# A change to a kernel

A Trainium2 kernel in Tile. Each change is traced through the code before it is run; then its result is given, and at the end why.

## The inputs

From the reference program:

~~~python
kernel_name = 'mk_cond_resid_d2_seqx_r4_6ac99e'
_drawn_inputs = setup_inputs
def setup_inputs(seed: int=0):
    np.random.seed(seed)
    _w = jnp.asarray
    def _rec_inputs():
        import jax
        import jax.numpy as jnp
        _rk = jax.random.key(seed)
        x = -0.000125 + 0.9999 * jax.random.normal(jax.random.fold_in(_rk, 1), (16, 256, 256), jnp.float32)
        _lenS = 256 - jax.random.randint(jax.random.fold_in(_rk, 7), (16,), 0, max(1, 256 // 4) + 1, jnp.int32)
        _lenS2 = 256 - jax.random.randint(jax.random.fold_in(_rk, 8), (16,), 0, max(1, 256 // 4) + 1, jnp.int32)
        cond_1024 = jax.random.uniform(jax.random.fold_in(_rk, 11), (16, 256), jnp.float32, 0.0, 0.999927)
        return (x, cond_1024)
    x, cond_1024 = _rec_inputs()
    def _L0_cond_setup():
        import jax, jax.numpy as jnp
        import numpy as np
        DT = 0.001
        key = jax.random.key(seed)
        k1, k2 = jax.random.split(key)
        inputs = jax.random.normal(k1, (16, 512, 256), dtype=jnp.float32)
        initial_state = jax.random.uniform(k2, (16, 256), dtype=jnp.float32)
        return {'inputs': inputs, 'initial_state': initial_state}
    _L0_cond_all = _L0_cond_setup()
    _L0_cond_in = {k: v for k, v in _L0_cond_all.items() if k in ()}
    del _L0_cond_all
    def _L1_cond_setup():
        import jax, jax.numpy as jnp
        import numpy as np
        D, HS, HE, E, K = (256, 512, 256, 8, 2)
        B, T = (4, 256)
        N_SHARED = 1
        key = jax.random.key(seed)
        ks = jax.random.split(key, 9)
        g = lambda k, shape, s: jax.random.normal(k, shape, jnp.float32) * s
        return {'x': g(ks[0], (B, T, D), 1.0), 't_emb': g(ks[1], (B, D), 1.0), 'router_W': g(ks[2], (2 * D, E), 0.01), 'router_bias': jnp.zeros((E,), jnp.float32), 'w1': g(ks[3], (D, HS), 0.02), 'w3': g(ks[4], (D, HS), 0.02), 'w2': g(ks[5], (HS, D), 0.02), 'W1e': g(ks[6], (E, D, HE), 0.02), 'W2e': g(ks[7], (E, HE, D), 0.02)}
    _L1_cond_all = _L1_cond_setup()
    _L1_cond_in = {k: v for k, v in _L1_cond_all.items() if k in ('router_W', 'router_bias', 'w1', 'w3', 'w2', 'W1e', 'W2e')}
    del _L1_cond_all
    return {'x': x, 'cond_1024': cond_1024, 'L1_cond_router_W': _L1_cond_in['router_W'], 'L1_cond_router_bias': _L1_cond_in['router_bias'], 'L1_cond_w1': _L1_cond_in['w1'], 'L1_cond_w3': _L1_cond_in['w3'], 'L1_cond_w2': _L1_cond_in['w2'], 'L1_cond_W1e': _L1_cond_in['W1e'], 'L1_cond_W2e': _L1_cond_in['W2e']}
def setup_inputs(seed=0):
    import zlib
    import numpy as np
    out = dict(_drawn_inputs(seed))
    spreads = {'L1_cond_router_bias': (0.0, 0.646)}
    factors = {'L1_cond_router_W': 5.024, 'L1_cond_W1e': 4.891, 'L1_cond_W2e': 4.037}
    for name, (base, spread) in spreads.items():
        noise = np.random.default_rng([zlib.crc32(name.encode()), seed]).standard_normal(out[name].shape)
        drawn = base * np.exp(spread * noise) if base else spread * noise
        out[name] = jnp.asarray(drawn.astype(out[name].dtype))
    for name, factor in factors.items():
        out[name] = (out[name] * factor).astype(out[name].dtype)
    return out
~~~

## The kernel

This version passes the check below.

~~~python
from contextlib import ExitStack
import numpy as np
import concourse.bass as bass
import concourse.tile as tile
from concourse import mybir
from concourse.bass import ts
from concourse.masks import make_identity
from concourse._compat import with_exitstack
F32 = mybir.dt.float32
I32 = mybir.dt.int32
AF = mybir.ActivationFunctionType
ALU = mybir.AluOpType
AX = mybir.AxisListType
PSUM = bass.MemoryType.PSUM
DRAM = bass.MemoryType.DRAM
DT = 0.001
SPIKE = float(np.float32(1.0) / np.float32(DT))
THIRD = float(np.float32(1.0) / np.float32(3.0))
BIG = 3.0e38
LOWEST = -87.0
P = 128
N = 512
SEG = 16
@with_exitstack
def kernel_body(
    ctx: ExitStack,
    tc: tile.TileContext,
    x: bass.AP,
    cond: bass.AP,
    router_w: bass.AP,
    router_b: bass.AP,
    w1: bass.AP,
    w3: bass.AP,
    w2: bass.AP,
    w1e: bass.AP,
    w2e: bass.AP,
    out: bass.AP,
):
    nc = tc.nc
    B, T, D = x.shape
    HS = w1.shape[1]
    E, _, HE = w1e.shape
    KD = D // P
    KH = HE // P
    KS = HS // P
    NB = N // T
    J = N // P
    NCHUNK = B * T // N
    NSEG = T // SEG
    const = ctx.enter_context(tc.tile_pool(name="const", bufs=1))
    xin = ctx.enter_context(tc.tile_pool(name="xin", bufs=3))
    prep = ctx.enter_context(tc.tile_pool(name="prep", bufs=2))
    tmp = ctx.enter_context(tc.tile_pool(name="tmp", bufs=1))
    rt = ctx.enter_context(tc.tile_pool(name="rt", bufs=2))
    hid = ctx.enter_context(tc.tile_pool(name="hid", bufs=3))
    outp = ctx.enter_context(tc.tile_pool(name="outp", bufs=2))
    dram = ctx.enter_context(tc.tile_pool(name="dram", bufs=2, space=DRAM))
    p_acc = ctx.enter_context(tc.tile_pool(name="p_acc", bufs=1, space=PSUM))
    p_h = ctx.enter_context(tc.tile_pool(name="p_h", bufs=4, space=PSUM))
    p_t = ctx.enter_context(tc.tile_pool(name="p_t", bufs=2, space=PSUM))
    xf = x.rearrange("b t d -> (b t) d")
    of = out.rearrange("b t d -> (b t) d")
    def load_x(i):
        xn = xin.tile([P, J, D], F32, tag="xn", name=f"xn_{i}")
        nc.sync.dma_start(out=xn, in_=xf[ts(i, N), :].rearrange("(j p) d -> p j d", p=P))
        return xn
    xns = {0: load_x(0)}
    cond_n = const.tile([B, D], F32)
    nc.scalar.dma_start(out=cond_n, in_=cond)
    rw = const.tile([P, 2 * KD, E], F32)
    nc.scalar.dma_start(out=rw, in_=router_w.rearrange("(k p) e -> p k e", p=P))
    rb = const.tile([P, E], F32)
    nc.scalar.dma_start(out=rb, in_=router_b.partition_broadcast(P))
    w1_sb = const.tile([P, KD, HS], F32)
    w3_sb = const.tile([P, KD, HS], F32)
    w2_sb = const.tile([P, KS, D], F32)
    nc.sync.dma_start(out=w1_sb, in_=w1.rearrange("(k p) h -> p k h", p=P))
    nc.scalar.dma_start(out=w3_sb, in_=w3.rearrange("(k p) h -> p k h", p=P))
    nc.sync.dma_start(out=w2_sb, in_=w2.rearrange("(s p) d -> p s d", p=P))
    w1e_sb = const.tile([P, E, KD, HE], F32)
    w2e_sb = const.tile([P, E, KH, D], F32)
    half = E // 2
    for g in range(2):
        es = ts(g, half)
        nc.scalar.dma_start(out=w1e_sb[:, es], in_=w1e[es].rearrange("e (k p) h -> p e k h", p=P))
        nc.sync.dma_start(out=w2e_sb[:, es], in_=w2e[es].rearrange("e (k p) d -> p e k d", p=P))
    xns[1] = load_x(1)
    ident = const.tile([P, P], F32)
    make_identity(nc, ident)
    keep = const.tile([P, KD * NB * T], F32)
    nc.gpsimd.memset(keep, 1.0)
    nc.gpsimd.memset(keep.rearrange("p (s q) -> p s q", q=SEG)[:, :, 0:1], 0.0)
    order = const.tile([P, J, E], F32)
    for e in range(E):
        nc.gpsimd.memset(order[:, :, e : e + 1], float(E - e))
    cond_t = const.tile([P, KD, B], F32)
    for k in range(KD):
        pc = p_t.tile([P, B], F32, tag="pt", name=f"pc_{k}")
        nc.tensor.transpose(pc, cond_n[:, ts(k, P)], ident[:B, :B])
        nc.vector.tensor_copy(cond_t[:, k, :], pc)
    rc = const.tile([E, B], F32)
    prc = p_t.tile([E, B], F32, tag="pt", name="prc")
    for k in range(KD):
        nc.tensor.matmul(
            prc, lhsT=rw[:, KD + k, :], rhs=cond_t[:, k, :], start=(k == 0), stop=(k == KD - 1)
        )
    nc.vector.tensor_copy(rc, prc)
    def prepare(i, made):
        xn = xns.pop(i)
        xt = prep.tile([P, KD, N], F32, tag="xt", name=f"xt_{i}")
        for k in range(KD):
            pt = p_t.tile([P, N], F32, tag="pt", name=f"pt_{i}_{k}")
            for j in range(J):
                nc.tensor.transpose(pt[:, ts(j, P)], xn[:, j, ts(k, P)], ident)
            nc.scalar.copy(xt[:, k, :], pt)
        if i + 2 < NCHUNK:
            xns[i + 2] = load_x(i + 2)
        xt2 = xt.rearrange("p k n -> p (k n)")
        G = KD * NB
        yield
        rates = tmp.tile([P, KD * N], F32, tag="rates", name=f"rates_{i}")
        nc.vector.tensor_scalar(rates, xt2, 0.0, DT, ALU.max, ALU.mult)
        seg = tmp.tile([P, KD * N], F32, tag="seg", name=f"seg_{i}")
        nc.vector.tensor_tensor_scan(seg, keep, rates, 0.0, ALU.mult, ALU.add)
        seg_v = seg.rearrange("p (g s q) -> p g s q", g=G, q=SEG)
        tot = tmp.tile([P, G, NSEG], F32, tag="tot", name=f"tot_{i}")
        nc.vector.memset(tot[:, :, 0:1], 0.0)
        nc.vector.tensor_copy(tot[:, :, 1:NSEG], seg_v[:, :, : NSEG - 1, SEG - 1])
        base = tmp.tile([P, G * NSEG], F32, tag="base", name=f"base_{i}")
        nc.vector.tensor_tensor_scan(
            base, keep[:, : G * NSEG], tot.rearrange("p g s -> p (g s)"), 0.0, ALU.mult, ALU.add
        )
        cs = tmp.tile([P, KD * N], F32, tag="cs", name=f"cs_{i}")
        nc.vector.tensor_tensor(
            cs.rearrange("p (s q) -> p s q", q=SEG),
            seg.rearrange("p (s q) -> p s q", q=SEG),
            base[:, :, None].to_broadcast([P, G * NSEG, SEG]),
            ALU.add,
        )
        yield
        c = tmp.tile([P, KD, NB, T + 1], F32, tag="c", name=f"c_{i}")
        cb = cond_t[:, :, ts(i, NB)]
        nc.vector.tensor_copy(c[:, :, :, 0], cb)
        nc.vector.tensor_tensor(
            c[:, :, :, 1:],
            cs.rearrange("p (k b t) -> p k b t", k=KD, b=NB),
            cb[:, :, :, None].to_broadcast([P, KD, NB, T]),
            ALU.add,
        )
        cf = c.rearrange("p k b t -> p (k b t)")
        ri = tmp.tile([P, G * (T + 1)], I32, tag="ri", name=f"ri_{i}")
        nc.vector.tensor_copy(ri, cf)
        up = tmp.tile([P, G * (T + 1)], F32, tag="up", name=f"up_{i}")
        nc.vector.tensor_tensor(up, ri, cf, ALU.is_gt)
        yield
        fl = tmp.tile([P, G, T + 1], F32, tag="fl", name=f"fl_{i}")
        nc.vector.tensor_tensor(fl.rearrange("p g t -> p (g t)"), ri, up, ALU.subtract)
        sp = tmp.tile([P, KD * N], F32, tag="sp", name=f"sp_{i}")
        nc.vector.tensor_tensor(
            sp.rearrange("p (g t) -> p g t", g=G), fl[:, :, 1:], fl[:, :, :T], ALU.subtract
        )
        x1 = prep.tile([P, KD, N], F32, tag="x1", name=f"x1_{i}", bufs=3)
        nc.vector.scalar_tensor_tensor(
            x1.rearrange("p k n -> p (k n)"), sp, SPIKE, xt2, ALU.mult, ALU.add
        )
        made["x1"] = x1
        yield
        pl = p_t.tile([E, N], F32, tag="pt", name=f"pl_{i}")
        for k in range(KD):
            nc.tensor.matmul(
                pl, lhsT=rw[:, k, :], rhs=x1[:, k, :], start=(k == 0), stop=(k == KD - 1)
            )
        lt = rt.tile([E, N], F32, tag="lt", name=f"lt_{i}")
        for b in range(NB):
            bb = i * NB + b
            nc.vector.tensor_scalar(
                lt[:, ts(b, T)], pl[:, ts(b, T)], rc[:, bb : bb + 1], LOWEST, ALU.add, ALU.max
            )
        pn = p_t.tile([P, J, E], F32, tag="pt", name=f"pn_{i}")
        for j in range(J):
            nc.tensor.transpose(pn[:, j, :], lt[:, ts(j, P)], ident[:E, :E])
        yield
        def small(tag, shape=(P, J, E)):
            return rt.tile(list(shape), F32, tag=tag, name=f"{tag}_{i}")
        def wide(a):
            return a[:, :, None].to_broadcast([P, J, E])
        s = small("s")
        nc.scalar.activation(s, pn, AF.Exp, scale=-1.0)
        nc.vector.tensor_scalar(s, s, 1.0, None, ALU.add)
        nc.vector.reciprocal(s, s)
        sel = small("sel")
        nc.vector.tensor_tensor(sel, s, rb[:, None, :].to_broadcast([P, J, E]), ALU.add)
        def first_best(sc, tag):
            best = small(f"best{tag}", (P, J))
            nc.vector.tensor_reduce(best, sc, AX.X, ALU.max)
            key = small(f"key{tag}")
            nc.vector.tensor_tensor(key, sc, wide(best), ALU.is_equal)
            nc.vector.tensor_tensor(key, key, order, ALU.mult)
            nc.vector.tensor_reduce(best, key, AX.X, ALU.max)
            hot = small(f"hot{tag}")
            nc.vector.tensor_tensor(hot, key, wide(best), ALU.is_equal)
            return hot
        hot1 = first_best(sel, "1")
        sel2 = small("sel2")
        nc.vector.scalar_tensor_tensor(sel2, hot1, -BIG, sel, ALU.mult, ALU.add)
        yield
        hot2 = first_best(sel2, "2")
        hot = small("hot")
        nc.vector.tensor_tensor(hot, hot1, hot2, ALU.add)
        picked = small("picked")
        nc.vector.tensor_tensor(picked, s, hot, ALU.mult)
        den = small("den", (P, J))
        nc.vector.tensor_reduce(den, picked, AX.X, ALU.add)
        ok = small("ok", (P, J))
        nc.vector.tensor_scalar(ok, den, 1e-9, None, ALU.is_gt)
        nc.vector.tensor_scalar(den, den, 1e-9, None, ALU.add)
        nc.vector.reciprocal(den, den)
        nc.vector.tensor_tensor(den, den, ok, ALU.mult)
        nc.vector.tensor_scalar(ok, ok, -0.5, 0.5, ALU.mult, ALU.add)
        nc.vector.tensor_tensor(picked, picked, wide(den), ALU.mult)
        nc.vector.tensor_tensor(hot, hot, wide(ok), ALU.mult)
        gates = small("gates")
        nc.vector.tensor_tensor(gates, picked, hot, ALU.add)
        pg = p_t.tile([J * E, P], F32, tag="pt", name=f"pg_{i}")
        nc.tensor.transpose(pg, gates.rearrange("p j e -> p (j e)"), ident)
        gt = rt.tile([J * E, P], F32, tag="gt", name=f"gt_{i}")
        nc.vector.tensor_copy(gt, pg)
        gd = dram.tile([J * E, P], F32, tag="gd", name=f"gd_{i}")
        nc.sync.dma_start(out=gd, in_=gt)
        gb = prep.tile([P, J, E, P], F32, tag="gb", name=f"gb_{i}")
        nc.sync.dma_start(
            out=gb.rearrange("p j e n -> p (j e n)"),
            in_=gd.rearrange("r n -> (r n)").partition_broadcast(P),
        )
        made["gates"] = gb
        yield
    def shared_hidden(i, x1, u):
        ht = hid.tile([P, 2, N], F32, tag="ht", name=f"hs_{i}_{u}")
        for q in range(2):
            cols = ts(2 * u + q, P)
            ps = []
            for w in (w1_sb, w3_sb):
                ph = p_h.tile([P, N], F32, tag="ph", name=f"ph_{i}_{u}_{q}_{len(ps)}")
                for k in range(KD):
                    nc.tensor.matmul(
                        ph, lhsT=w[:, k, cols], rhs=x1[:, k, :], start=(k == 0), stop=(k == KD - 1)
                    )
                ps.append(ph)
            act = hid.tile([P, N], F32, tag="act", name=f"as_{i}_{u}_{q}")
            nc.scalar.activation(act, ps[0], AF.Silu)
            nc.vector.tensor_tensor(ht[:, q, :], act, ps[1], ALU.mult)
        return ht
    def expert_hidden(i, x1, gb, e):
        ht = hid.tile([P, 2, N], F32, tag="ht", name=f"he_{i}_{e}")
        for q in range(KH):
            ph = p_h.tile([P, N], F32, tag="ph", name=f"phe_{i}_{e}_{q}")
            for k in range(KD):
                nc.tensor.matmul(
                    ph,
                    lhsT=w1e_sb[:, e, k, ts(q, P)],
                    rhs=x1[:, k, :],
                    start=(k == 0),
                    stop=(k == KD - 1),
                )
            act = hid.tile([P, N], F32, tag="act", name=f"ae_{i}_{e}_{q}")
            nc.scalar.activation(act, ph, AF.Gelu)
            nc.vector.tensor_tensor(
                ht[:, q, :].rearrange("p (j n) -> p j n", j=J),
                act.rearrange("p (j n) -> p j n", j=J),
                gb[:, :, e, :],
                ALU.mult,
            )
        return ht
    def finish(i, o):
        on = outp.tile([P, J, D], F32, tag="on", name=f"on_{i}")
        for h in range(J // 2):
            po = p_t.tile([P, 2, D], F32, tag="pt", name=f"po_{i}_{h}")
            for q in range(2):
                for k in range(KD):
                    nc.tensor.transpose(po[:, q, ts(k, P)], o[:, k, ts(2 * h + q, P)], ident)
            nc.scalar.copy(on[:, ts(h, 2), :], po)
        nc.sync.dma_start(out=of[ts(i, N), :].rearrange("(j p) d -> p j d", p=P), in_=on)
    units = KS // 2 + E
    made = {}
    for _ in prepare(0, made):
        pass
    done = None
    for i in range(NCHUNK):
        x1, gb = made["x1"], made["gates"]
        made = {}
        ahead = prepare(i + 1, made) if i + 1 < NCHUNK else iter(())
        acc = [p_acc.tile([P, N], F32, tag=f"acc{k}", name=f"acc_{i}_{k}") for k in range(KD)]
        def hidden(u):
            if u < KS // 2:
                return shared_hidden(i, x1, u)
            return expert_hidden(i, x1, gb, u - KS // 2)
        ht = hidden(0)
        for u in range(units):
            after = hidden(u + 1) if u + 1 < units else None
            if u == 0 and done is not None:
                finish(*done)
            for k in range(KD):
                for q in range(2):
                    w = w2_sb[:, 2 * u + q, :] if u < KS // 2 else w2e_sb[:, u - KS // 2, q, :]
                    nc.tensor.matmul(
                        acc[k],
                        lhsT=w[:, ts(k, P)],
                        rhs=ht[:, q, :],
                        start=(u == 0 and q == 0),
                        stop=(u == units - 1 and q == 1),
                    )
            ht = after
            next(ahead, None)
        for _ in ahead:
            pass
        o = outp.tile([P, KD, N], F32, tag="o", name=f"o_{i}")
        for k in range(KD):
            nc.vector.scalar_tensor_tensor(
                o[:, k, :], acc[k], THIRD, x1[:, k, :], ALU.mult, ALU.add
            )
        done = (i, o)
    finish(*done)
_INS = [
    "x",
    "cond_1024",
    "L1_cond_router_W",
    "L1_cond_router_bias",
    "L1_cond_w1",
    "L1_cond_w3",
    "L1_cond_w2",
    "L1_cond_W1e",
    "L1_cond_W2e",
]
def kernel(**inputs):
    import concourse.bacc as _bacc
    import concourse.tile as _tile
    from concourse.bass_utils import run_bass_kernel_spmd as _run
    nc = _bacc.Bacc("TRN2", target_bir_lowering=False, num_devices=1)
    arrays, args = {}, []
    for name in _INS:
        a = np.ascontiguousarray(inputs[name])
        arrays[f"in_{name}_dram"] = a
        args.append(
            nc.dram_tensor(
                f"in_{name}_dram", a.shape, mybir.dt.from_np(a.dtype), kind="ExternalInput"
            ).ap()
        )
    args.append(
        nc.dram_tensor("out_0_dram", inputs["x"].shape, F32, kind="ExternalOutput").ap()
    )
    with _tile.TileContext(nc) as tc:
        kernel_body(tc, *args)
    r = _run(nc, [arrays], core_ids=[0])
    return r.results[0]["out_0_dram"]
~~~

## The check

Each version is built for the chip and then run in the instruction-level simulator with its race detector on. The run must end, and the outputs must be finite and agree with the reference within bounds. A version can fail by a data race, a semaphore race, a deadlock, NaN or inf, wrong values, a read of memory that it has not written, or a refusal by the build. The simulator fills memory that was never written with NaN and refuses most reads of bytes that still belong to an earlier tile. Tile gives a tile its slot at its first write; tiles of one tag take their slots in the order in which the code first writes them, while other ready work may be reordered; a deadlock over slots is found when the kernel is built. The race detector takes semaphore waits and drains, with what follows from them, as order. Queue order serves between TensorE's matmuls and transposes, except in the row-tile case below; on another engine it does not order a compute instruction's write after an earlier compute instruction's read, whatever the distance. It also counts as data races, when nothing orders them, two engines on one PSUM bank and 32-partition quadrant, reads included; two matmuls from different row tiles of one tiling mode into one bank and quadrant; and two Pool instructions in which different Q7 cores both read or both write the same 16 partitions, the cores being counted from each operand's start partition. A wait on an engine's compute instruction covers its earlier compute instructions. Most reads of SBUF or PSUM bytes last written under another tensor's name are refused, padding included.

## Change 1, to the kernel above

~~~diff
--- before.py
+++ after.py
@@ -3,16 +3,21 @@
 import concourse.bass as bass
 import concourse.tile as tile
 from concourse import mybir
+from concourse.ap import dram_disjoint_views
 from concourse.bass import ts
 from concourse.masks import make_identity
 from concourse._compat import with_exitstack
 F32 = mybir.dt.float32
+BF16 = mybir.dt.bfloat16
 I32 = mybir.dt.int32
 AF = mybir.ActivationFunctionType
 ALU = mybir.AluOpType
 AX = mybir.AxisListType
 PSUM = bass.MemoryType.PSUM
 DRAM = bass.MemoryType.DRAM
+PE = mybir.EngineType.PE
+SP = mybir.EngineType.SP
+ACT = mybir.EngineType.Activation
 DT = 0.001
 SPIKE = float(np.float32(1.0) / np.float32(DT))
 THIRD = float(np.float32(1.0) / np.float32(3.0))
@@ -21,6 +26,8 @@
 P = 128
 N = 512
 SEG = 16
+TOPK = 2
+EARLY = 5
 @with_exitstack
 def kernel_body(
     ctx: ExitStack,
@@ -40,26 +47,36 @@
     B, T, D = x.shape
     HS = w1.shape[1]
     E, _, HE = w1e.shape
+    NT = B * T
     KD = D // P
     KH = HE // P
     KS = HS // P
     NB = N // T
     J = N // P
-    NCHUNK = B * T // N
+    NCHUNK = NT // N
     NSEG = T // SEG
+    NBLK = NT * TOPK // P + E - 1
+    REGION = NT + P
+    SPARE = (E - 1) * P
+    EW = KD * HE + KH * D
     const = ctx.enter_context(tc.tile_pool(name="const", bufs=1))
-    xin = ctx.enter_context(tc.tile_pool(name="xin", bufs=3))
+    xin = ctx.enter_context(tc.tile_pool(name="xin", bufs=2))
     prep = ctx.enter_context(tc.tile_pool(name="prep", bufs=2))
     tmp = ctx.enter_context(tc.tile_pool(name="tmp", bufs=1))
     rt = ctx.enter_context(tc.tile_pool(name="rt", bufs=2))
-    hid = ctx.enter_context(tc.tile_pool(name="hid", bufs=3))
-    outp = ctx.enter_context(tc.tile_pool(name="outp", bufs=2))
-    dram = ctx.enter_context(tc.tile_pool(name="dram", bufs=2, space=DRAM))
-    p_acc = ctx.enter_context(tc.tile_pool(name="p_acc", bufs=1, space=PSUM))
+    keepp = ctx.enter_context(tc.tile_pool(name="keepp", bufs=NCHUNK))
+    hid = ctx.enter_context(tc.tile_pool(name="hid", bufs=2))
+    blk = ctx.enter_context(tc.tile_pool(name="blk", bufs=3))
+    gat = ctx.enter_context(tc.tile_pool(name="gat", bufs=12))
+    dram = ctx.enter_context(tc.tile_pool(name="dram", bufs=1, space=DRAM))
     p_h = ctx.enter_context(tc.tile_pool(name="p_h", bufs=4, space=PSUM))
     p_t = ctx.enter_context(tc.tile_pool(name="p_t", bufs=2, space=PSUM))
+    p_acc = ctx.enter_context(tc.tile_pool(name="p_acc", bufs=2, space=PSUM))
     xf = x.rearrange("b t d -> (b t) d")
     of = out.rearrange("b t d -> (b t) d")
+    xs = dram.tile([E * REGION + SPARE, D], F32, name="xs")
+    ys = dram.tile([NBLK * P, D], F32, name="ys")
+    xs_w = dram_disjoint_views(xs, NT * TOPK // P + E + 1)
     def load_x(i):
         xn = xin.tile([P, J, D], F32, tag="xn", name=f"xn_{i}")
         nc.sync.dma_start(out=xn, in_=xf[ts(i, N), :].rearrange("(j p) d -> p j d", p=P))
@@ -67,8 +84,8 @@
     xns = {0: load_x(0)}
     cond_n = const.tile([B, D], F32)
     nc.scalar.dma_start(out=cond_n, in_=cond)
-    rw = const.tile([P, 2 * KD, E], F32)
-    nc.scalar.dma_start(out=rw, in_=router_w.rearrange("(k p) e -> p k e", p=P))
+    rw_n = const.tile([P, 2 * KD, E], F32)
+    nc.scalar.dma_start(out=rw_n, in_=router_w.rearrange("(k p) e -> p k e", p=P))
     rb = const.tile([P, E], F32)
     nc.scalar.dma_start(out=rb, in_=router_b.partition_broadcast(P))
     w1_sb = const.tile([P, KD, HS], F32)
@@ -77,37 +94,87 @@
     nc.sync.dma_start(out=w1_sb, in_=w1.rearrange("(k p) h -> p k h", p=P))
     nc.scalar.dma_start(out=w3_sb, in_=w3.rearrange("(k p) h -> p k h", p=P))
     nc.sync.dma_start(out=w2_sb, in_=w2.rearrange("(s p) d -> p s d", p=P))
-    w1e_sb = const.tile([P, E, KD, HE], F32)
-    w2e_sb = const.tile([P, E, KH, D], F32)
+    xns[1] = load_x(1)
+    we = const.tile([P, E * EW], F32)
+    we_v = we.rearrange("p (e k h) -> p e k h", e=E, h=HE)
     half = E // 2
     for g in range(2):
         es = ts(g, half)
-        nc.scalar.dma_start(out=w1e_sb[:, es], in_=w1e[es].rearrange("e (k p) h -> p e k h", p=P))
-        nc.sync.dma_start(out=w2e_sb[:, es], in_=w2e[es].rearrange("e (k p) d -> p e k d", p=P))
-    xns[1] = load_x(1)
+        for k in range(KD):
+            nc.scalar.dma_start(
+                out=we_v[:, es, k], in_=w1e[es, ts(k, P), :].rearrange("e p h -> p e h")
+            )
+        for k in range(KH):
+            nc.sync.dma_start(
+                out=we_v[:, es, KD + k], in_=w2e[es, ts(k, P), :].rearrange("e p d -> p e d")
+            )
     ident = const.tile([P, P], F32)
     make_identity(nc, ident)
     keep = const.tile([P, KD * NB * T], F32)
     nc.gpsimd.memset(keep, 1.0)
     nc.gpsimd.memset(keep.rearrange("p (s q) -> p s q", q=SEG)[:, :, 0:1], 0.0)
     order = const.tile([P, J, E], F32)
+    region = const.tile([P, J, E], F32)
     for e in range(E):
         nc.gpsimd.memset(order[:, :, e : e + 1], float(E - e))
+        nc.gpsimd.memset(region[:, :, e : e + 1], float(e * REGION))
+    zero = const.tile([P, D], F32)
+    nc.gpsimd.memset(zero, 0.0)
+    nc.sync.dma_start(
+        out=xs_w[NT * TOPK // P + E][E * REGION :, :].rearrange("(s p) d -> p s d", p=P),
+        in_=zero[:, None, :].to_broadcast([P, E - 1, D]),
+    )
+    ones_b = const.tile([P, P], BF16)
+    nc.gpsimd.memset(ones_b, 1.0)
+    before_b = const.tile([P, P], BF16)
+    nc.gpsimd.memset(before_b, 1.0)
+    nc.gpsimd.affine_select(
+        out=before_b,
+        in_=before_b,
+        compare_op=ALU.is_gt,
+        fill=0.0,
+        base=0,
+        pattern=[[1, P]],
+        channel_multiplier=-1,
+    )
+    bidx_i = const.tile([P, 1], I32)
+    nc.gpsimd.iota(bidx_i, pattern=[[0, 1]], base=0, channel_multiplier=1)
+    bidx = const.tile([P, 1], F32)
+    nc.vector.tensor_copy(bidx, bidx_i)
+    rw = const.tile([P, 2 * KD, 32], F32)
+    nc.vector.memset(rw, 0.0)
+    nc.vector.tensor_copy(rw[:, :, :E], rw_n)
     cond_t = const.tile([P, KD, B], F32)
     for k in range(KD):
         pc = p_t.tile([P, B], F32, tag="pt", name=f"pc_{k}")
         nc.tensor.transpose(pc, cond_n[:, ts(k, P)], ident[:B, :B])
         nc.vector.tensor_copy(cond_t[:, k, :], pc)
-    rc = const.tile([E, B], F32)
-    prc = p_t.tile([E, B], F32, tag="pt", name="prc")
-    for k in range(KD):
-        nc.tensor.matmul(
-            prc, lhsT=rw[:, KD + k, :], rhs=cond_t[:, k, :], start=(k == 0), stop=(k == KD - 1)
-        )
+    cond_v = cond_t.rearrange("p k (i b) -> p k i b", b=NB)
+    rc = const.tile([P, NCHUNK], F32)
+    prc = p_t.tile([P, NCHUNK], F32, tag="pt", name="prc")
+    for j in range(J):
+        for k in range(KD):
+            nc.tensor.matmul(
+                prc[ts(j, 32), :],
+                lhsT=rw[:, KD + k, :],
+                rhs=cond_v[:, k, :, j * P // T],
+                start=(k == 0),
+                stop=(k == KD - 1),
+            )
     nc.vector.tensor_copy(rc, prc)
-    def prepare(i, made):
+    counts = const.tile([P, E], F32)
+    nc.vector.memset(counts, 0.0)
+    counts_b = [const.tile([P, E], BF16, name=f"counts_b{i}") for i in range(2)]
+    nc.vector.memset(counts_b[0], 0.0)
+    NTT = NT // P
+    chosen = [const.tile([P, NTT, E], F32, name=f"chosen{q}") for q in range(TOPK)]
+    row_f = [const.tile([P, NTT], F32, name=f"row_f{q}") for q in range(TOPK)]
+    x1s, x1ts, gates = {}, {}, {}
+    shared_done = set()
+    def prepare(i):
         xn = xns.pop(i)
         xt = prep.tile([P, KD, N], F32, tag="xt", name=f"xt_{i}")
+        rates = tmp.tile([P, KD * N], F32, tag="ta", name=f"rates_{i}")
         for k in range(KD):
             pt = p_t.tile([P, N], F32, tag="pt", name=f"pt_{i}_{k}")
             for j in range(J):
@@ -117,10 +184,9 @@
             xns[i + 2] = load_x(i + 2)
         xt2 = xt.rearrange("p k n -> p (k n)")
         G = KD * NB
-        yield
-        rates = tmp.tile([P, KD * N], F32, tag="rates", name=f"rates_{i}")
         nc.vector.tensor_scalar(rates, xt2, 0.0, DT, ALU.max, ALU.mult)
-        seg = tmp.tile([P, KD * N], F32, tag="seg", name=f"seg_{i}")
+        yield
+        seg = tmp.tile([P, KD * N], F32, tag="tb", name=f"seg_{i}")
         nc.vector.tensor_tensor_scan(seg, keep, rates, 0.0, ALU.mult, ALU.add)
         seg_v = seg.rearrange("p (g s q) -> p g s q", g=G, q=SEG)
         tot = tmp.tile([P, G, NSEG], F32, tag="tot", name=f"tot_{i}")
@@ -130,7 +196,7 @@
         nc.vector.tensor_tensor_scan(
             base, keep[:, : G * NSEG], tot.rearrange("p g s -> p (g s)"), 0.0, ALU.mult, ALU.add
         )
-        cs = tmp.tile([P, KD * N], F32, tag="cs", name=f"cs_{i}")
+        cs = tmp.tile([P, KD * N], F32, tag="ta", name=f"cs_{i}")
         nc.vector.tensor_tensor(
             cs.rearrange("p (s q) -> p s q", q=SEG),
             seg.rearrange("p (s q) -> p s q", q=SEG),
@@ -138,7 +204,7 @@
             ALU.add,
         )
         yield
-        c = tmp.tile([P, KD, NB, T + 1], F32, tag="c", name=f"c_{i}")
+        c = tmp.tile([P, KD, NB, T + 1], F32, tag="tb", name=f"c_{i}")
         cb = cond_t[:, :, ts(i, NB)]
         nc.vector.tensor_copy(c[:, :, :, 0], cb)
         nc.vector.tensor_tensor(
@@ -148,44 +214,52 @@
             ALU.add,
         )
         cf = c.rearrange("p k b t -> p (k b t)")
-        ri = tmp.tile([P, G * (T + 1)], I32, tag="ri", name=f"ri_{i}")
+        ri = tmp.tile([P, G * (T + 1)], I32, tag="tc", name=f"ri_{i}")
         nc.vector.tensor_copy(ri, cf)
-        up = tmp.tile([P, G * (T + 1)], F32, tag="up", name=f"up_{i}")
+        up = tmp.tile([P, G * (T + 1)], F32, tag="ta", name=f"up_{i}")
         nc.vector.tensor_tensor(up, ri, cf, ALU.is_gt)
         yield
-        fl = tmp.tile([P, G, T + 1], F32, tag="fl", name=f"fl_{i}")
+        fl = tmp.tile([P, G, T + 1], F32, tag="tb", name=f"fl_{i}")
         nc.vector.tensor_tensor(fl.rearrange("p g t -> p (g t)"), ri, up, ALU.subtract)
-        sp = tmp.tile([P, KD * N], F32, tag="sp", name=f"sp_{i}")
+        sp = tmp.tile([P, KD * N], F32, tag="ta", name=f"sp_{i}")
         nc.vector.tensor_tensor(
             sp.rearrange("p (g t) -> p g t", g=G), fl[:, :, 1:], fl[:, :, :T], ALU.subtract
         )
-        x1 = prep.tile([P, KD, N], F32, tag="x1", name=f"x1_{i}", bufs=3)
+        x1 = keepp.tile([P, KD, N], F32, tag="x1", name=f"x1_{i}", bufs=5)
         nc.vector.scalar_tensor_tensor(
             x1.rearrange("p k n -> p (k n)"), sp, SPIKE, xt2, ALU.mult, ALU.add
         )
-        made["x1"] = x1
-        yield
-        pl = p_t.tile([E, N], F32, tag="pt", name=f"pl_{i}")
+        x1s[i] = x1
+        yield
+        pl = p_t.tile([P, P], F32, tag="pt", name=f"pl_{i}")
         for k in range(KD):
-            nc.tensor.matmul(
-                pl, lhsT=rw[:, k, :], rhs=x1[:, k, :], start=(k == 0), stop=(k == KD - 1)
-            )
-        lt = rt.tile([E, N], F32, tag="lt", name=f"lt_{i}")
-        for b in range(NB):
-            bb = i * NB + b
-            nc.vector.tensor_scalar(
-                lt[:, ts(b, T)], pl[:, ts(b, T)], rc[:, bb : bb + 1], LOWEST, ALU.add, ALU.max
-            )
-        pn = p_t.tile([P, J, E], F32, tag="pt", name=f"pn_{i}")
-        for j in range(J):
-            nc.tensor.transpose(pn[:, j, :], lt[:, ts(j, P)], ident[:E, :E])
-        yield
-        def small(tag, shape=(P, J, E)):
-            return rt.tile(list(shape), F32, tag=tag, name=f"{tag}_{i}")
+            for j in range(J):
+                nc.tensor.matmul(
+                    pl[ts(j, 32), :],
+                    lhsT=rw[:, k, :],
+                    rhs=x1[:, k, ts(j, P)],
+                    start=(k == 0),
+                    stop=(k == KD - 1),
+                )
+        lt = rt.tile([P, P], F32, tag="lt", name=f"lt_{i}")
+        nc.vector.tensor_scalar(lt, pl, rc[:, i : i + 1], LOWEST, ALU.add, ALU.max)
+        x1t = keepp.tile([P, J, D], F32, tag="x1t", name=f"x1t_{i}")
+        for h in range(J // 2):
+            px = p_t.tile([P, 2, D], F32, tag="pt", name=f"px_{i}_{h}")
+            for q in range(2):
+                for k in range(KD):
+                    nc.tensor.transpose(px[:, q, ts(k, P)], x1[:, k, ts(2 * h + q, P)], ident)
+            nc.scalar.copy(x1t[:, ts(h, 2), :], px)
+        x1ts[i] = x1t
+        pn = p_t.tile([P, J, 32], F32, tag="pt", name=f"pn_{i}")
+        nc.tensor.transpose(pn.rearrange("p j e -> p (j e)"), lt, ident)
+        yield
+        def small(tag, shape=(P, J, E), dt=F32):
+            return rt.tile(list(shape), dt, tag=tag, name=f"{tag}_{i}")
         def wide(a):
             return a[:, :, None].to_broadcast([P, J, E])
         s = small("s")
-        nc.scalar.activation(s, pn, AF.Exp, scale=-1.0)
+        nc.scalar.activation(s, pn[:, :, :E], AF.Exp, scale=-1.0)
         nc.vector.tensor_scalar(s, s, 1.0, None, ALU.add)
         nc.vector.reciprocal(s, s)
         sel = small("sel")
@@ -197,129 +271,290 @@
             nc.vector.tensor_tensor(key, sc, wide(best), ALU.is_equal)
             nc.vector.tensor_tensor(key, key, order, ALU.mult)
             nc.vector.tensor_reduce(best, key, AX.X, ALU.max)
-            hot = small(f"hot{tag}")
+            hot = chosen[tag][:, ts(i, J), :]
             nc.vector.tensor_tensor(hot, key, wide(best), ALU.is_equal)
             return hot
-        hot1 = first_best(sel, "1")
+        hots = [first_best(sel, 0)]
         sel2 = small("sel2")
-        nc.vector.scalar_tensor_tensor(sel2, hot1, -BIG, sel, ALU.mult, ALU.add)
-        yield
-        hot2 = first_best(sel2, "2")
-        hot = small("hot")
-        nc.vector.tensor_tensor(hot, hot1, hot2, ALU.add)
-        picked = small("picked")
-        nc.vector.tensor_tensor(picked, s, hot, ALU.mult)
+        nc.vector.scalar_tensor_tensor(sel2, hots[0], -BIG, sel, ALU.mult, ALU.add)
+        yield
+        hots.append(first_best(sel2, 1))
+        hot = small("hot", dt=BF16)
+        nc.vector.tensor_tensor(hot, hots[0], hots[1], ALU.add)
+        pr = p_t.tile([P, J, E], F32, tag="pt", name=f"pr_{i}")
+        nc.tensor.matmul(pr, lhsT=before_b, rhs=hot, start=True, stop=False)
+        for d in range(1, J):
+            nc.tensor.matmul(
+                pr[:, d:, :], lhsT=ones_b, rhs=hot[:, : J - d, :], start=False, stop=False
+            )
+        nc.tensor.matmul(
+            pr,
+            lhsT=ones_b,
+            rhs=counts_b[i % 2][:, None, :].to_broadcast([P, J, E]),
+            start=False,
+            stop=True,
+        )
+        seen = small("seen", (P, E))
+        nc.vector.tensor_reduce(seen, hot.rearrange("p j e -> p e j"), AX.X, ALU.add)
+        nc.vector.tensor_tensor(counts, counts, seen, ALU.add)
+        nc.vector.tensor_copy(counts_b[(i + 1) % 2], counts)
+        row = small("row")
+        nc.vector.tensor_tensor(row, pr, region, ALU.add)
+        ri2 = small("rowi", (P, TOPK * J), I32)
+        for q in range(TOPK):
+            mine = small(f"mine{q}")
+            nc.vector.tensor_tensor(mine, row, hots[q], ALU.mult)
+            nc.vector.tensor_reduce(row_f[q][:, ts(i, J)], mine, AX.X, ALU.add)
+            nc.vector.tensor_copy(ri2[:, ts(q, J)], row_f[q][:, ts(i, J)])
+        for j in range(J):
+            for q in range(TOPK):
+                nc.gpsimd.indirect_dma_start(
+                    out=xs_w[(i * J + j) * TOPK + q][:, :],
+                    out_offset=bass.IndirectOffsetOnAxis(
+                        ap=ri2[:, q * J + j : q * J + j + 1], axis=0
+                    ),
+                    in_=x1t[:, j, :],
+                    in_offset=None,
+                )
+        yield
+        gq = keepp.tile([P, TOPK, J], F32, tag="gq", name=f"gq_{i}")
+        for q in range(TOPK):
+            pick = small(f"pick{q}")
+            nc.vector.tensor_tensor(pick, s, hots[q], ALU.mult)
+            nc.vector.tensor_reduce(gq[:, q, :], pick, AX.X, ALU.add)
         den = small("den", (P, J))
-        nc.vector.tensor_reduce(den, picked, AX.X, ALU.add)
+        nc.vector.tensor_tensor(den, gq[:, 0, :], gq[:, 1, :], ALU.add)
         ok = small("ok", (P, J))
         nc.vector.tensor_scalar(ok, den, 1e-9, None, ALU.is_gt)
         nc.vector.tensor_scalar(den, den, 1e-9, None, ALU.add)
         nc.vector.reciprocal(den, den)
         nc.vector.tensor_tensor(den, den, ok, ALU.mult)
         nc.vector.tensor_scalar(ok, ok, -0.5, 0.5, ALU.mult, ALU.add)
-        nc.vector.tensor_tensor(picked, picked, wide(den), ALU.mult)
-        nc.vector.tensor_tensor(hot, hot, wide(ok), ALU.mult)
-        gates = small("gates")
-        nc.vector.tensor_tensor(gates, picked, hot, ALU.add)
-        pg = p_t.tile([J * E, P], F32, tag="pt", name=f"pg_{i}")
-        nc.tensor.transpose(pg, gates.rearrange("p j e -> p (j e)"), ident)
-        gt = rt.tile([J * E, P], F32, tag="gt", name=f"gt_{i}")
-        nc.vector.tensor_copy(gt, pg)
-        gd = dram.tile([J * E, P], F32, tag="gd", name=f"gd_{i}")
-        nc.sync.dma_start(out=gd, in_=gt)
-        gb = prep.tile([P, J, E, P], F32, tag="gb", name=f"gb_{i}")
-        nc.sync.dma_start(
-            out=gb.rearrange("p j e n -> p (j e n)"),
-            in_=gd.rearrange("r n -> (r n)").partition_broadcast(P),
-        )
-        made["gates"] = gb
-        yield
-    def shared_hidden(i, x1, u):
-        ht = hid.tile([P, 2, N], F32, tag="ht", name=f"hs_{i}_{u}")
-        for q in range(2):
-            cols = ts(2 * u + q, P)
-            ps = []
-            for w in (w1_sb, w3_sb):
-                ph = p_h.tile([P, N], F32, tag="ph", name=f"ph_{i}_{u}_{q}_{len(ps)}")
-                for k in range(KD):
-                    nc.tensor.matmul(
-                        ph, lhsT=w[:, k, cols], rhs=x1[:, k, :], start=(k == 0), stop=(k == KD - 1)
-                    )
-                ps.append(ph)
-            act = hid.tile([P, N], F32, tag="act", name=f"as_{i}_{u}_{q}")
-            nc.scalar.activation(act, ps[0], AF.Silu)
-            nc.vector.tensor_tensor(ht[:, q, :], act, ps[1], ALU.mult)
-        return ht
-    def expert_hidden(i, x1, gb, e):
-        ht = hid.tile([P, 2, N], F32, tag="ht", name=f"he_{i}_{e}")
-        for q in range(KH):
-            ph = p_h.tile([P, N], F32, tag="ph", name=f"phe_{i}_{e}_{q}")
+        for q in range(TOPK):
+            nc.vector.tensor_tensor(gq[:, q, :], gq[:, q, :], den, ALU.mult)
+            nc.vector.tensor_tensor(gq[:, q, :], gq[:, q, :], ok, ALU.add)
+        nc.vector.tensor_scalar(gq, gq, THIRD, None, ALU.mult)
+        gates[i] = gq
+        yield
+    def shared_hidden(i, u, ht):
+        x1 = x1s[i]
+        ps = []
+        for w in (w1_sb, w3_sb):
+            ph = p_h.tile([P, N], F32, tag="ph", name=f"ph_{i}_{u}_{len(ps)}")
             for k in range(KD):
                 nc.tensor.matmul(
-                    ph,
-                    lhsT=w1e_sb[:, e, k, ts(q, P)],
-                    rhs=x1[:, k, :],
-                    start=(k == 0),
-                    stop=(k == KD - 1),
+                    ph, lhsT=w[:, k, ts(u, P)], rhs=x1[:, k, :], start=(k == 0), stop=(k == KD - 1)
                 )
-            act = hid.tile([P, N], F32, tag="act", name=f"ae_{i}_{e}_{q}")
-            nc.scalar.activation(act, ph, AF.Gelu)
-            nc.vector.tensor_tensor(
-                ht[:, q, :].rearrange("p (j n) -> p j n", j=J),
-                act.rearrange("p (j n) -> p j n", j=J),
-                gb[:, :, e, :],
-                ALU.mult,
-            )
-        return ht
-    def finish(i, o):
-        on = outp.tile([P, J, D], F32, tag="on", name=f"on_{i}")
+            ps.append(ph)
+        act = hid.tile([P, N], F32, tag="act", name=f"as_{i}_{u}")
+        nc.scalar.activation(act, ps[0], AF.Silu)
+        nc.vector.tensor_tensor(ht[:, u, :], act, ps[1], ALU.mult)
+    def shared_out(i, ht, h):
+        pa = p_acc.tile([P, 2, D], F32, tag="acc", name=f"pa_{i}_{h}")
+        for q in range(2):
+            for s in range(KS):
+                nc.tensor.matmul(
+                    pa[:, q, :],
+                    lhsT=ht[:, s, ts(2 * h + q, P)],
+                    rhs=w2_sb[:, s, :],
+                    start=(s == 0),
+                    stop=(s == KS - 1),
+                )
+        bs = x1ts[i][:, ts(h, 2), :]
+        nc.vector.scalar_tensor_tensor(bs, pa, THIRD, bs, ALU.mult, ALU.add)
+    def shared(i, between):
+        ht = hid.tile([P, KS, N], F32, tag="ht", name=f"hs_{i}")
+        for u in range(KS):
+            shared_hidden(i, u, ht)
+            between()
+            between()
         for h in range(J // 2):
-            po = p_t.tile([P, 2, D], F32, tag="pt", name=f"po_{i}_{h}")
-            for q in range(2):
-                for k in range(KD):
-                    nc.tensor.transpose(po[:, q, ts(k, P)], o[:, k, ts(2 * h + q, P)], ident)
-            nc.scalar.copy(on[:, ts(h, 2), :], po)
-        nc.sync.dma_start(out=of[ts(i, N), :].rearrange("(j p) d -> p j d", p=P), in_=on)
-    units = KS // 2 + E
-    made = {}
-    for _ in prepare(0, made):
+            shared_out(i, ht, h)
+            if h == J // 2 - 1:
+                shared_done.add(i)
+            between()
+    pending = []
+    for i in range(NCHUNK):
+        pending.append(prepare(i))
+    def advance():
+        while pending:
+            try:
+                next(pending[0])
+                return
+            except StopIteration:
+                pending.pop(0)
+    while 0 not in x1s:
+        advance()
+    for i in range(EARLY):
+        shared(i, advance)
+    while pending:
+        advance()
+    pcnt = p_t.tile([P, E], F32, tag="pt", name="pcnt")
+    nc.tensor.matmul(pcnt, lhsT=ones_b, rhs=counts_b[NCHUNK % 2], start=True, stop=True)
+    ends_i = const.tile([P, E], I32)
+    nc.vector.tensor_tensor(ends_i, pcnt, region[:, 0, :], ALU.add)
+    FITS = "made on the chip from counts that add up to the number of rows"
+    for e in range(E):
+        eng, dma = ((SP, nc.sync), (ACT, nc.scalar))[e % 2]
+        end = nc.values_load(
+            ends_i[0:1, e : e + 1],
+            engines=[eng],
+            min_val=e * REGION,
+            max_val=e * REGION + NT,
+            skip_runtime_bounds_check_because=FITS,
+        )
+        dma.dma_start(out=xs_w[NT * TOPK // P + e][bass.ds(end, P), :], in_=zero)
+    nblk_i = const.tile([P, E], I32)
+    nc.vector.tensor_scalar(nblk_i, pcnt, float(P - 1), None, ALU.add)
+    nc.vector.tensor_scalar(nblk_i, nblk_i, 7, None, ALU.arith_shift_right)
+    nblk = const.tile([P, E], F32)
+    nc.vector.tensor_copy(nblk, nblk_i)
+    ends = const.tile([P, E], F32)
+    nc.vector.tensor_tensor_scan(ends, keep[:, 1 : E + 1], nblk, 0.0, ALU.mult, ALU.add)
+    past = const.tile([P, E], F32)
+    nc.vector.tensor_scalar(past, ends, bidx, None, ALU.is_le)
+    which = const.tile([P, 1], F32)
+    nc.vector.tensor_reduce(which, past, AX.X, ALU.add)
+    nc.vector.tensor_tensor(past, past, nblk, ALU.mult)
+    first = const.tile([P, 1], F32)
+    nc.vector.tensor_reduce(first, past, AX.X, ALU.add)
+    nc.vector.tensor_tensor(first, bidx, first, ALU.subtract)
+    nc.vector.tensor_scalar(first, first, float(P), None, ALU.mult)
+    table_f = const.tile([P, 2], F32)
+    nc.vector.scalar_tensor_tensor(
+        table_f[:, 0:1], which, float(REGION), first, ALU.mult, ALU.add
+    )
+    nc.vector.tensor_scalar(table_f[:, 1:2], which, float(E - 1), float(EW), ALU.min, ALU.mult)
+    table = const.tile([P, 2], I32)
+    nc.vector.tensor_copy(table, table_f)
+    move = const.tile([P, E], F32)
+    nc.vector.tensor_tensor(move, ends, nblk, ALU.subtract)
+    nc.vector.scalar_tensor_tensor(move, move, float(P), region[:, 0, :], ALU.mult, ALU.subtract)
+    rows = []
+    for q in range(TOPK):
+        by = const.tile([P, NTT, E], F32, name=f"by{q}")
+        nc.vector.tensor_tensor(
+            by, chosen[q], move[:, None, :].to_broadcast([P, NTT, E]), ALU.mult
+        )
+        at = const.tile([P, NTT], F32, name=f"at{q}")
+        nc.vector.tensor_reduce(at, by, AX.X, ALU.add)
+        nc.vector.tensor_tensor(at, at, row_f[q], ALU.add)
+        at_i = const.tile([P, NTT], I32, name=f"at_i{q}")
+        nc.vector.tensor_copy(at_i, at)
+        rows.append(at_i)
+    block = {}
+    def load_block(b):
+        row = nc.values_load(
+            table[b : b + 1, 0:1],
+            engines=[SP],
+            min_val=0,
+            max_val=E * REGION + SPARE - P,
+            skip_runtime_bounds_check_because=FITS,
+        )
+        xb = blk.tile([P, D], F32, tag="xb", name=f"xb_{b}", bufs=6)
+        nc.sync.dma_start(out=xb, in_=xs[bass.ds(row, P), :])
+        block[b] = {"xb": xb}
+    def turn(src, name, tag, copy):
+        pt = p_t.tile([P, KD, P], F32, tag="pt", name=f"p{name}")
+        for k in range(KD):
+            nc.tensor.transpose(pt[:, k, :], src[:, ts(k, P)], ident)
+        t = blk.tile([P, KD, P], F32, tag=tag, name=name)
+        copy(t, pt)
+        return t
+    def turn_x(b):
+        block[b]["xt"] = turn(block[b].pop("xb"), f"xbt_{b}", "xbt", nc.vector.tensor_copy)
+    def up(b):
+        off = nc.values_load(
+            table[b : b + 1, 1:2],
+            engines=[PE],
+            min_val=0,
+            max_val=(E - 1) * EW,
+            skip_runtime_bounds_check_because=FITS,
+        )
+        block[b]["off"] = off
+        xt = block[b].pop("xt")
+        ph = p_h.tile([P, HE], F32, tag="ph", name=f"phe_{b}")
+        for k in range(KD):
+            nc.tensor.matmul(
+                ph,
+                lhsT=xt[:, k, :],
+                rhs=we[:, bass.ds(off + k * HE, HE)],
+                start=(k == 0),
+                stop=(k == KD - 1),
+            )
+        hb = blk.tile([P, HE], F32, tag="hb", name=f"hb_{b}")
+        nc.scalar.activation(hb, ph, AF.Gelu)
+        block[b]["hb"] = hb
+    def turn_h(b):
+        block[b]["ht"] = turn(block[b].pop("hb"), f"hbt_{b}", "hbt", nc.vector.tensor_copy)
+    def down(b):
+        off, ht = block[b]["off"], block[b].pop("ht")
+        py = p_acc.tile([P, D], F32, tag="acc", name=f"py_{b}")
+        for k in range(KH):
+            nc.tensor.matmul(
+                py,
+                lhsT=ht[:, k, :],
+                rhs=we[:, bass.ds(off + KD * HE + k * D, D)],
+                start=(k == 0),
+                stop=(k == KH - 1),
+            )
+        yb = blk.tile([P, D], F32, tag="yb", name=f"yb_{b}")
+        nc.scalar.copy(yb, py)
+        nc.sync.dma_start(out=ys[ts(b, P), :], in_=yb)
+        del block[b]
+    AHEAD = 4
+    for b in range(AHEAD):
+        load_block(b)
+    for b in range(NBLK + 3):
+        if b + AHEAD < NBLK:
+            load_block(b + AHEAD)
+        if b < NBLK:
+            turn_x(b)
+        if 0 <= b - 3 < NBLK:
+            down(b - 3)
+        if 0 <= b - 2 < NBLK:
+            turn_h(b - 2)
+        if 0 <= b - 1 < NBLK:
+            up(b - 1)
+    got = {}
+    def fetch(t):
+        for q in range(TOPK):
+            yg = gat.tile([P, D], F32, tag="yg", name=f"yg_{t}_{q}")
+            nc.gpsimd.indirect_dma_start(
+                out=yg,
+                out_offset=None,
+                in_=ys[:, :],
+                in_offset=bass.IndirectOffsetOnAxis(
+                    ap=rows[q][:, t : t + 1], axis=0
+                ),
+            )
+            got[t, q] = yg
+    def add(t):
+        i, j = divmod(t, J)
+        bs = x1ts[i][:, j, :]
+        for q in range(TOPK):
+            nc.vector.scalar_tensor_tensor(
+                bs, got.pop((t, q)), gates[i][:, q, j : j + 1], bs, ALU.mult, ALU.add
+            )
+        if j == J - 1:
+            assert i in shared_done
+            nc.sync.dma_start(
+                out=of[ts(i, N), :].rearrange("(j p) d -> p j d", p=P), in_=x1ts[i]
+            )
+    def combine():
+        for t in range(NT // P):
+            fetch(t)
+            if t >= 4:
+                add(t - 4)
+            yield
+        for t in range(NT // P - 4, NT // P):
+            add(t)
+        yield
+    comb = combine()
+    for i in range(EARLY, NCHUNK):
+        shared(i, lambda: next(comb, None))
+    for _ in comb:
         pass
-    done = None
-    for i in range(NCHUNK):
-        x1, gb = made["x1"], made["gates"]
-        made = {}
-        ahead = prepare(i + 1, made) if i + 1 < NCHUNK else iter(())
-        acc = [p_acc.tile([P, N], F32, tag=f"acc{k}", name=f"acc_{i}_{k}") for k in range(KD)]
-        def hidden(u):
-            if u < KS // 2:
-                return shared_hidden(i, x1, u)
-            return expert_hidden(i, x1, gb, u - KS // 2)
-        ht = hidden(0)
-        for u in range(units):
-            after = hidden(u + 1) if u + 1 < units else None
-            if u == 0 and done is not None:
-                finish(*done)
-            for k in range(KD):
-                for q in range(2):
-                    w = w2_sb[:, 2 * u + q, :] if u < KS // 2 else w2e_sb[:, u - KS // 2, q, :]
-                    nc.tensor.matmul(
-                        acc[k],
-                        lhsT=w[:, ts(k, P)],
-                        rhs=ht[:, q, :],
-                        start=(u == 0 and q == 0),
-                        stop=(u == units - 1 and q == 1),
-                    )
-            ht = after
-            next(ahead, None)
-        for _ in ahead:
-            pass
-        o = outp.tile([P, KD, N], F32, tag="o", name=f"o_{i}")
-        for k in range(KD):
-            nc.vector.scalar_tensor_tensor(
-                o[:, k, :], acc[k], THIRD, x1[:, k, :], ALU.mult, ALU.add
-            )
-        done = (i, o)
-    finish(*done)
 _INS = [
     "x",
     "cond_1024",
~~~

### Trace

1. Hunks in order.
   - Header: adds `dram_disjoint_views`, `BF16`, the engine names, `TOPK = 2` and `EARLY = 5`.
   - Pools: `xin` goes to 2, `keepp` has 8, `gat` has 12, `p_acc` has 2; DRAM tiles `xs` and `ys` are added.
   - Constants: one `we` tile, `region`, `zero`, `ones_b`, `before_b`, `bidx`, a padded `rw`, and `rc` as [128, 8].
   - `prepare`: tags `ta/tb/tc`, routing in 32-column strips, `x1t`, ranks in `pr`, scatters into `xs`.
   - Shared path: output by token, added into `x1t`.
   - Expert phase: 71 blocks read at register offsets, results to `ys`.
   - Combine: gathers from `ys`, adds into `x1t`, stores.

2. Space. NT = 4096 and NCHUNK = 8. SBUF per partition: const about 57 KiB (`we` 32, `w1/w3/w2` 12, `keep` 4, the rest small), xin 8, xt 8, tmp 13, rt 4, x1 20, x1t 32, hid 20, blk 18, gat 12. The sum is about 192 KiB against about 208. PSUM is 4 + 2 + 2 = 8 banks, and the largest tile (`px`, 2×256 fp32) is 2048 bytes. Both fit.

3. Do the shared tmp tags, one slot each, form a cycle? Tag `ta` holds rates, cs, up, sp; `tb` holds seg, c, fl.
   - cs is written after the seg scan, the last reader of rates.
   - c follows cs, the last reader of seg; up follows the write of c, the last reader of cs.
   - fl follows up, the last reader of c; sp follows fl, the last reader of up.
   - Only `next(pending[0])` advances, so chunks do not interleave. Every slot frees before its next first write.

4. Is `x1` short with 5 slots? `prepare` yields 8 times, with x1_i at step 8i+4. Four steps run first, then each `shared` runs 4·2+2 = 10. x1_5 comes at step 44 and needs x1_0, last read by shared(0) in steps 5 to 14. x1_7 comes at step 60 and needs x1_2, finished by step 34. Chunks 5 to 7 stay resident for the late shared calls. shared(4) starts after step 44, with x1_4 at 36. All are released by earlier code.

5. Does the in-place `bs` spoil a scatter? The scatter of chunk i is emitted at step 8i+7; `shared_out(i, ...)` comes no earlier than 10i+12. For i = 0 that is 7 against 12. The write follows the DMA read in the trace, so Tile draws the WAR wait.

6. Routing strips. `pl[ts(j, 32), :]` has 32 weight columns at partitions 0/32/64/96, which the Trainium skill's tensor-engine page allows as column tiles. Four groups are open together across k, but in different quadrants of one bank, whose zero regions are independent by the PSUM page. `rw` was zeroed, so all 128 rows of `pl` are written. `rhs=cond_v[:, k, :, j * P // T]` picks b = 0,0,1,1 for j = 0..3, giving [128, 8], and column i is the right scalar. The transpose puts expert e of block j at `pn[:, j, e]`, and `:E` is read.

7. Ranks. `before_b` keeps 1 where n − p > 0, so lhsT[k, m] is 1 for k < m: a strict prefix. The d loop adds hot block j−d to block j, and the last matmul adds counts. The first matmul covers all 32 columns with start, so partial-width later ones accumulate. Per-partition counts are at most 32, exact in bf16. `counts_b` alternates: chunk i reads i%2 and writes the other; after chunk 7, index 0 holds the total, which `counts_b[NCHUNK % 2]` names. Row numbers stay below 8·4224, exact in fp32.

8. Are all read rows of `xs` written? The scatter fills positions 0..count−1 in region e; the zero DMA writes [end, end+128), at most e·4224+4096+128, the region's edge. A last partial block reads at most 127 rows past end. For empty regions nblk is 0. View indices run 0..63, 64..71 and 72, within 73. Writes are disjoint in fact; how the helper tells the read `xs[bass.ds(row, P), :]` about every view is in lines not printed.

9. Block table. NBLK = 71; total nblk lies in 64..71. For b past the total, `which` is 8 and row = 8·4224 + (b − total)·128, at most 6·128, the last of 7 spare blocks, written by view 72. The weight offset uses min(which, 7)·1024, and the largest slice ends at 7168+1024 = 8192, the width of `we`. `keep[:, 1 : E + 1]` holds ones, as zeros sit only at multiples of 16. The shift by 7 works on an int32 tile with an integer immediate, in raw-bit form. No range is exceeded.

10. Expert loop slots. At trip b the order is load(b+4), turn_x(b), down(b−3), turn_h(b−2), up(b−1). xb holds 5 of 6; xbt, hb and hbt at most 2 of 3 each. Each `pt` is copied out at once. Trip 0 only loads and turns; trip 73 only does down(70). One register per block lives on TensorE for about three trips; whether the allocator keeps that if loads are hoisted is not printed.

11. Gather. `move` = (ends − nblk)·128 − region; adding row_f gives start·128 + position, the block row written by `ys[ts(b, P), :]`. All 71 blocks are stored first, and `in_=ys[:, :]` overlaps them all, so each gather waits. Live yg tiles: 5·2 = 10 of 12.

12. Is the store early for chunks 5 to 7? The store of chunk 5 follows add(23), emitted at combine step 28, after shared(5) ended (step 10). Chunk 6 stores at step 32, after all 30 shared steps. Chunk 7 stores in the tail. `assert i in shared_done` holds each time. Partial adds before the shared term commute.

13. Values. x1 + shared/3 + gate·expert/3 equals the old sum, since the gate multiplied after Gelu and before a linear product; `gq` carries den, ok and THIRD.

14. Engine legality. VectorE takes at most one PSUM tensor each time (`pr` with region, `pa` with bs). Pool touches SBUF only, all from partition 0. `ones_b` and hot are both bf16. Indirect DMAs go from gpsimd.

15. No fault is found. The riskiest access is the register-addressed read of `xs` after 73 view writes; the rows are closed by the zero fill `[bass.ds(end, P), :]`, and its ordering rests on the helper. Register pressure is the second doubt. The forecast is that the version passes.

Verdict before the run: it passes the check (chance of passing: 79 in 100).

### Result

The version passed the check. It also gave the right result on a Trainium2 chip.

## Why change 1 passed

A near version was refused by the build:

~~~text
ValueError: Not enough space for pool "gat" with 12 kb per partition, max_allocated=0 in MemoryType.SB. There was 11.71875 kb per partition left
  Pool allocated at kernel.py:70
  line 573, in kernel: kernel_body(tc, *args)
~~~

From that version to this one (the hunks that bear on the fault; 8 others are left out):

~~~diff
--- before.py
+++ after.py
@@ -168,10 +167,13 @@
     counts_b = [const.tile([P, E], BF16, name=f"counts_b{i}") for i in range(2)]
     nc.vector.memset(counts_b[0], 0.0)
-    x1s, x1ts, rows, gates = {}, {}, {}, {}
+    NTT = NT // P
+    chosen = [const.tile([P, NTT, E], F32, name=f"chosen{q}") for q in range(TOPK)]
+    row_f = [const.tile([P, NTT], F32, name=f"row_f{q}") for q in range(TOPK)]
+    x1s, x1ts, gates = {}, {}, {}
     shared_done = set()
     def prepare(i):
         xn = xns.pop(i)
         xt = prep.tile([P, KD, N], F32, tag="xt", name=f"xt_{i}")
-        rates = tmp.tile([P, KD * N], F32, tag="rates", name=f"rates_{i}")
+        rates = tmp.tile([P, KD * N], F32, tag="ta", name=f"rates_{i}")
         for k in range(KD):
             pt = p_t.tile([P, N], F32, tag="pt", name=f"pt_{i}_{k}")
@@ -185,5 +187,5 @@
         nc.vector.tensor_scalar(rates, xt2, 0.0, DT, ALU.max, ALU.mult)
         yield
-        seg = tmp.tile([P, KD * N], F32, tag="seg", name=f"seg_{i}")
+        seg = tmp.tile([P, KD * N], F32, tag="tb", name=f"seg_{i}")
         nc.vector.tensor_tensor_scan(seg, keep, rates, 0.0, ALU.mult, ALU.add)
         seg_v = seg.rearrange("p (g s q) -> p g s q", g=G, q=SEG)
@@ -195,5 +197,5 @@
             base, keep[:, : G * NSEG], tot.rearrange("p g s -> p (g s)"), 0.0, ALU.mult, ALU.add
         )
-        cs = tmp.tile([P, KD * N], F32, tag="cs", name=f"cs_{i}")
+        cs = tmp.tile([P, KD * N], F32, tag="ta", name=f"cs_{i}")
         nc.vector.tensor_tensor(
             cs.rearrange("p (s q) -> p s q", q=SEG),
@@ -203,5 +205,5 @@
         )
         yield
-        c = tmp.tile([P, KD, NB, T + 1], F32, tag="c", name=f"c_{i}")
+        c = tmp.tile([P, KD, NB, T + 1], F32, tag="tb", name=f"c_{i}")
         cb = cond_t[:, :, ts(i, NB)]
         nc.vector.tensor_copy(c[:, :, :, 0], cb)
@@ -213,12 +215,12 @@
         )
         cf = c.rearrange("p k b t -> p (k b t)")
-        ri = tmp.tile([P, G * (T + 1)], I32, tag="ri", name=f"ri_{i}")
+        ri = tmp.tile([P, G * (T + 1)], I32, tag="tc", name=f"ri_{i}")
         nc.vector.tensor_copy(ri, cf)
-        up = tmp.tile([P, G * (T + 1)], F32, tag="up", name=f"up_{i}")
+        up = tmp.tile([P, G * (T + 1)], F32, tag="ta", name=f"up_{i}")
         nc.vector.tensor_tensor(up, ri, cf, ALU.is_gt)
         yield
-        fl = tmp.tile([P, G, T + 1], F32, tag="fl", name=f"fl_{i}")
+        fl = tmp.tile([P, G, T + 1], F32, tag="tb", name=f"fl_{i}")
         nc.vector.tensor_tensor(fl.rearrange("p g t -> p (g t)"), ri, up, ALU.subtract)
-        sp = tmp.tile([P, KD * N], F32, tag="sp", name=f"sp_{i}")
+        sp = tmp.tile([P, KD * N], F32, tag="ta", name=f"sp_{i}")
         nc.vector.tensor_tensor(
             sp.rearrange("p (g t) -> p g t", g=G), fl[:, :, 1:], fl[:, :, :T], ALU.subtract
~~~

SBUF space is the place the near version's run shows breaking. It stopped at pool "gat": 12 tiles of [P, D] fp32, 12 × 1024 bytes = 12 KiB, with 11.71875 KiB left, so 288 bytes short.

There the one-slot `tmp` pool had eight separate large tags: `rates`, `seg`, `cs`, `c`, `ri`, `up`, `fl`, `sp`. Before padding that is 4 × 4096 + 4 × 4112 = 32832 bytes. This version folds them into `ta`, `tb` and `tc`, 3 × 4112 = 12336 bytes, saving 20496. The printed hunks add `chosen` and `row_f`, which take back 2304 bytes. `by`, `at` and `at_i` are 2560 bytes in this version; the hunks that would show whether they are new are not printed. Even if all five are new, they take back about 4.8 KiB, far less than the saving, and `gat` was only 288 bytes short, so it fits. The arithmetic is from the code, the refusal from the message, and the rule that tags share slots sized to the largest tile from Tile's rules.

Sharing is safe only because each lifetime ends in time. `cs` takes `ta` after the `seg` scan has read `rates`; `c` takes `tb` after `cs` has read `seg`; `up` takes `ta` after `c` has read `cs`; `fl` takes `tb` after `up` has read `cf`; `sp` takes `ta` after `fl` has read `up`. `ri` keeps `tc` to itself because it lives across both. `next(pending[0])` keeps chunks from interleaving in the code's order.

The trace in hindsight. Steps 2 and 3 decided it: the sum recounts to about 192 KiB, and no shared tag is reused before its last reader. Step 15 ranked the `xs` read as riskiest, while the near version failed on space, which step 2 had closed.

The result settles the two open doubts for these inputs: the `dram_disjoint_views` ordering and the register pressure of step 10; both rested on unprinted lines. Step 9's "in raw-bit form" was a guess for an arithmetic shift; the Trainium skill's scalar-operand page lists only logical shifts as exact there. Step 12's commuting adds were not needed: chunk 5 is first added to at combine step 25, after its shared term is in by step 10, and chunks 6 and 7 likewise.

To carry over. When a rewrite adds large resident tiles and folds scratch tags together, add up every pool per partition in bytes, then check for each shared one-slot tag that the last reader of the old tile is written before the first write of the next.
